# A change to a kernel

A Trainium2 kernel in raw Bass. Each change is traced through the code before it is run; then its result is given, and at the end why.

## The inputs

The reference program's inputs, by name, type and shape:

~~~text
L0_attn_a_x: float32 [8, 256, 128]
L0_attn_a_Mq: float32 [128, 512]
L0_attn_a_Mk: float32 [128, 512]
L0_attn_a_Mv: float32 [128, 128]
L0_attn_b_wq: float32 [128, 128]
L0_attn_b_w_down: float32 [128, 64]
L0_attn_b_wk_up: float32 [64, 128]
L0_attn_b_wv_up: float32 [64, 128]
L0_attn_b_wo: float32 [128, 128]
L0_ffn_w_gate: float32 [128, 8]
L0_ffn_b_gate: float32 [8]
L0_ffn_W1: float32 [8, 128, 512]
L0_ffn_b1: float32 [8, 512]
L0_ffn_W2: float32 [8, 512, 128]
L0_ffn_b2: float32 [8, 128]
~~~

## The kernel

This version passes the check below. Parts that the changes do not touch are left out, as marked.

~~~python
from contextlib import ExitStack
import numpy as np
import concourse.bass as bass
from concourse import mybir
ALU = mybir.AluOpType
ACT = mybir.ActivationFunctionType
AX = mybir.AxisListType
F32 = mybir.dt.float32
BF16 = mybir.dt.bfloat16
I32 = mybir.dt.int32
U32 = mybir.dt.uint32
P = 128
D = 128
B = 8
T = 256
NT = B * T // P
EPS = 1e-5
HA = 8
KA = 64
VA = D // HA
RT = T // HA
SCALE_A = 1.0 / 8.0
NE = 8
MLP = 512
MC = MLP // P
SLOTS = NT + NE - 1
REGION = NT * P
ROWS = NE * REGION + (SLOTS - NT) * P
W = D + 1
CHUNKS = -(-ROWS * W // (P * P))
TURN = 6
HB = 16
DB = D // HB
LAT = 64
PAGE = 32
NPG = T // PAGE
SCALE_B = float(1.0 / np.sqrt(np.float32(DB)))
MASKED = -1e30
class Chain:
    def __init__(self, eng, sem):
        self.eng, self.sem, self.base, self.k = eng, sem, 0, 0
    def inc(self, ins):
        ins.then_inc(self.sem, 1)
        self.k += 1
    def wait(self):
        self.eng.wait_ge(self.sem, self.base + self.k)
    def link(self, ins):
        self.inc(ins)
        self.wait()
    def restart(self, base):
        self.base, self.k = base, 0
def build(nc, x_in, Mq_in, Mk_in, Mv_in, wq_in, wdown_in, wkup_in, wvup_in, wo_in,
          wg_in, bg_in, W1_in, b1_in, W2_in, b2_in, cst_in, sel_in, out, xs_dram):
    with ExitStack() as ctx:
        def sb(name, shape, dt=F32):
            return ctx.enter_context(nc.sbuf_tensor(name, shape, dt))
        def sem(name):
            return ctx.enter_context(nc.semaphore(name))
# ... lines 59 to 63 left out
        def const(name):
            a, b = CST[name]
            return cst[:, a:b]
# ... lines 67 to 75 left out
        QT = sb("QT", [P, 2, HA, P])
        keys = sb("keys", [P, 2 * 2 * 4 * HA * RT])
        KH = keys[:, 0:2 * 4 * HA * RT].rearrange("p (a s j i) -> p a s j i", a=2, s=4, i=RT)
        Va = sb("Va", [P, 2, 2, HA * VA])
        E = sb("E", [P, 4, 2, 2, T])
# ... lines 81 to 84 left out
        OT = sb("OT", [P, 2, 2, 4, RT])
# ... lines 86 to 121 left out
        xg = sb("xg", [P, 2, W])
        token = sb("token", [P, TURN, 1], U32)
        xgT = sb("xgT", [D, 2, P])
        W1s = sb("W1s", [D, 2, MLP])
        hT = sb("hT", [P, 2, MC, P])
        yo = sb("yo", [P, 2, D])
        yg = sb("yg", [P, NT, W])
        sel = sb("sel", [P, HB, P], BF16)
# ... lines 130 to 156 left out
        pb = [ctx.enter_context(nc.psum_tensor(f"bank{i}", [P, 512], F32)) for i in range(4)]
        S4 = ctx.enter_context(nc.psum_tensor("S4", [P, 4, 512], F32))
        S = [S4[:, 0:2, :], S4[:, 2:4, :]]
# ... lines 160 to 180 left out
        for n in range(2):
            ffn.append({k: sem(f"f{n}_{k}") for k in
                        ("logits", "chain", "chain1", "chain2", "exp", "counts", "rank", "totals", "pos", "go",
                         "table", "padded", "scat0", "scat1",
                         "in0", "in1", "xt", "xgT", "w", "h", "hTa", "hTd", "y", "yo",
                         "out0", "out1", "x")})
        gathered = [sem(f"gathered{c}") for c in range(B)]
# ... lines 188 to 198 left out
        flat = nc.dram_tensor("rows", (CHUNKS * P * P,), F32).ap()
        rows = flat[0:ROWS * W].rearrange("(r w) -> r w", w=W)
        y_dram = xs_dram
        block = ctx.enter_context(nc.Block())
        copies = [(sel[:, 4 * k:4 * k + 4, :], yg[:, 4 * k:4 * k + 4, 0:D]) for k in range(4)]
# ... lines 204 to 208 left out
        def own(n, c):
            return n == 3 or (n == 1 and isinstance(c, int) and c >= B - 2)
        def normed(n, c, p):
            if own(n, c):
                return yg[:, 2 * c:2 * c + 2, 0:D]
            return xnb[:, p, :, 0:D]
        def rows_of(n, c, p):
            if own(n, c):
                return yg[:, 2 * c:2 * c + 2, :]
            return xnb[:, p, :, :]
        def waits(eng, s, value):
            if not isinstance(value, int) or value > 0:
                eng.wait_ge(s, value)
        def live(tile):
            return not isinstance(tile, int) or 0 <= tile < SLOTS
        def there(b):
            return not isinstance(b, int) or 0 <= b < B
        def b_rounds(eng, round_):
            for b in (-1, 0):
                round_(b, b % 2)
            with eng.Fori(0, 2) as h:
                round_(h * 2 + 1, 1)
                round_(h * 2 + 2, 0)
            for b in range(5, B + 1):
                round_(b, b % 2)
        def router_at(b, point):
            return {(5, 0): 1, (6, 0): 2, (7, 0): 3, (7, 1): 4, (7, 2): 5, (7, 3): 6, (8, 0): 7}.get(
                (b, point) if isinstance(b, int) else None)
        def b_parts(eng, chain, p, k):
            def part(i, k):
                m = ((0, 2, 5), (0, 1, 4))[i][k]
                return (qs, ks)[i][:, p, :, :, 8 * m:8 * m + 8].rearrange("p u h d -> p (u h) d")
            def view(t, i):
                return t[:, i, :, :].rearrange("p u (h d) -> p (u h) d", d=DB)
            if k == 0:
                flat = [turn[:, j, :, :, :].rearrange("p i u c -> p (i u c)") for j in range(2)]
                chain.inc(eng.tensor_tensor(rest[:, :, :, :].rearrange("p i u c -> p (i u c)"), flat[0], flat[1], ALU.add))
            for i in range(2):
                if k == 0:
                    chain.inc(eng.tensor_tensor(part(i, 0), view(turn[:, 0, :, :, :], i), view(turn[:, 1, :, :, :], i),
                                                ALU.add))
                elif k == 1:
                    chain.inc(eng.tensor_tensor(part(i, 1), view(rest, i), part(i, 0), ALU.subtract))
# ... lines 252 to 255 left out
        def hidden(par, c):
            return S4[:, 2 * par + c // 2, (c % 2) * P:(c % 2 + 1) * P]
        def slot_steps(eng, step, last):
            held = None
            for s in range(-1, 3):
                held = step(s, s % TURN, held)
            each = TURN
            with eng.Fori(0, (SLOTS - 5) // each) as k:
                held = None
                for i in range(each):
                    held = step(k * each + (3 + i), (3 + i) % TURN, held)
            held = None
            for s in range(SLOTS - 2, last + 1):
                held = step(s, s % TURN, held)
        x_view = x_in.rearrange("b (u p) d -> p (b u) d", p=P)
        out_view = out.rearrange("b (u p) d -> p (b u) d", p=P)
        def ffn_return(eng, n, odd):
            f = ffn[n]
            eng.wait_ge(f["out0"], 16 * ((SLOTS + 1) // 2))
            eng.wait_ge(f["out1"], 16 * (SLOTS // 2))
            for c in range(odd, B, 2):
                eng.dma_start(yg[:, 2 * c:2 * c + 2, 0:D],
                              y_dram[c * T:(c + 1) * T, :].rearrange("(u p) d -> p u d", p=P)
                              ).then_inc(gathered[c], 16)
        @block.sync
        def _(sp):
# ... lines 282 to 303 left out
            def ffn_loads(n):
# ... lines 305 to 308 left out
                def load(s, par):
                    at = sp.value_load(row[0:1, bass.ds(s, 1)], min_val=0, max_val=ROWS - P)
                    waits(sp, f["xgT"], s - 1)
                    sp.dma_start(xg[:, par, :], rows[bass.ds(at, P), :]).then_inc(f[f"in{par}"], 16)
                load(0, 0)
                load(1, 1)
# ... lines 315 to 325 left out
        def evacuate_a(eng, p, i, bank):
            copy = eng.tensor_copy if eng.engine == mybir.EngineType.DVE else eng.copy
            j0 = 4 * bank
            if i == 0:
                src = pb[bank][:, :].rearrange("p (j t) -> p j t", j=4)
                if eng.engine == mybir.EngineType.DVE:
                    return eng.tensor_scalar(QT[:, p, j0:j0 + 4, :], src, SCALE_A, None, ALU.mult)
                return eng.mul(QT[:, p, j0:j0 + 4, :], src, SCALE_A)
            if i == 1:
# ... lines 335 to 340 left out
        def _(dve):
            def norm_stats(n, c, p):
                s = norm[n]
                for u in range(2):
                    dve.bn_stats(stat[:, p, u, :], x[:, bass.ds(c * 2 + u, 1), :].squeeze(1)).then_inc(s["stats"], 1)
                dve.wait_ge(s["stats"], c * 2 + 2)
                dve.sem_inc(s["go"], 1)
                for u in range(2):
                    last = dve.bn_aggr(mv[:, p, u, :], stat[:, p, u, :])
                last.then_inc(s["mv"], 1)
            def norm_apply(n, c, p):
# ... lines 352 to 365 left out
                for u in range(2):
                    last = dve.tensor_scalar(normed(n, c, p)[:, u, :], x[:, bass.ds(c * 2 + u, 1), :].squeeze(1),
                                             mv[:, p, u, 0:1], rstd[:, p, u:u + 1], ALU.subtract, ALU.mult)
                if n == 1 and not own(n, c):
                    last = dve.tensor_copy(xnb[:, p, :, D:D + 1],
                                           const("tokens")[:, bass.ds(c * 2, 2)].unsqueeze(2))
                last.then_inc(s["xn"], 1)
            def route_logits(n, c, p, bank):
# ... lines 374 to 377 left out
                chain.link(dve.tensor_tensor(lg[:, :, :], bank[:, 0:2 * NE].rearrange("p (t e) -> p t e", e=NE),
                                             bg[:, :].unsqueeze(1).to_broadcast([P, 2, NE]), ALU.add))
                chain.link(dve.tensor_reduce(lmax[:, :], lg[:, :, :], AX.X, ALU.max))
                lmb = lmax[:, :].unsqueeze(2).to_broadcast([P, 2, NE])
                chain.inc(dve.tensor_tensor(lsub[:, bass.ds(c * 2, 2), :], lg[:, :, :], lmb, ALU.subtract))
                chain.link(dve.tensor_tensor(cand[:, :, :], lg[:, :, :], lmb, ALU.is_equal))
                chain.link(dve.tensor_tensor(cand[:, :, :], cand[:, :, :],
# ... lines 385 to 388 left out
                assert chain.k == 7
                dve.tensor_tensor(pair[:, :], onehot[:, 0, :], onehot[:, 1, :], ALU.add).then_inc(f["counts"], 1)
            def route_places(n, c, p, bank):
                f = ffn[n]
                chain = Chain(dve, f["chain2"])
                chain.restart(c * 5)
                dve.wait_ge(f["rank"], c + 1)
                chain.link(dve.tensor_tensor(place[:, 0, :], bank[:, 2 * NE:3 * NE], const("region"), ALU.add))
                chain.link(dve.tensor_tensor(place[:, 1, :], place[:, 0, :], onehot[:, 0, :], ALU.add))
                chain.link(dve.tensor_tensor(mine[:, :, :], place[:, :, :], onehot[:, :, :], ALU.mult))
                chain.link(dve.tensor_reduce(pos_f[:, :], mine[:, :, :], AX.X, ALU.add))
                last = dve.tensor_copy(pos[:, bass.ds(c * 2, 2)], pos_f[:, :])
                if not own(2 * n + 1, c):
                    last = dve.tensor_copy(posb[:, p, :], pos_f[:, :])
                last.then_inc(f["pos"], 1)
                chain.link(dve.tensor_tensor(sofar[:, :], sofar[:, :], pair[:, :], ALU.add))
                assert chain.k == 5
            def router_first(n, h):
                if there(h - 2): route_logits(n, h - 2, h % 2, pb[3])
            def router_second(n, h):
                if there(h - 2): route_places(n, h - 2, h % 2, pb[3])
            def a_norm(c):
                if there(c): norm_apply(0, c, c % 2)
                if there(c + 1):
                    dve.wait_ge(x_loaded[(c + 1) // 2], 16)
                    norm_stats(0, c + 1, (c + 1) % 2)
# ... lines 415 to 422 left out
            def a_evacuate(b, p, i):
                dve.wait_ge(a_proj, b * 5 + 2 * i + 1)
                evacuate_a(dve, p, i, 0).then_inc(a_evd, 1)
# ... lines 426 to 461 left out
            def a_recip(g, q):
                dve.wait_ge(a_exp, g + 1)
                dve.reciprocal(rden[:, q, :], den[:, q, :]).then_inc(a_rden, 1)
            def a_outT(g, q):
                dve.wait_ge(a_av, g + 1)
                dve.tensor_copy(OT[:, :, :, q, :], pb[2][:, 0:128].rearrange("p (h j i) -> p h j i", h=2, j=2)
                                ).then_inc(a_ot, 1)
            def a_add(b, bank=pb[3]):
                dve.wait_ge(a_f, b + 1)
                xs = x[:, bass.ds(b * 2, 2), :]
                dve.tensor_tensor(xs, xs, bank[:, 0:256].rearrange("p (h c) -> p h c", h=2), ALU.add
                                  ).then_inc(a_x, 1)
            for i in range(3):
# ... lines 475 to 486 left out
            for hp in range(4):
                a_step(7, hp, 1, True, False)
            a_recip(31, 3)
            a_outT(30, 2)
# ... lines 491 to 499 left out
            def ffn_table(n):
# ... lines 501 to 504 left out
                link(dve.tensor_tensor(above[:, :, :], pb[3][:, 3 * NE:4 * NE].unsqueeze(2).to_broadcast([P, NE, NT]),
                                       const("steps").unsqueeze(1).to_broadcast([P, NE, NT]), ALU.is_gt))
                link(dve.tensor_reduce(tiles[:, 0, :], above[:, :, :], AX.X, ALU.add))
                link(dve.tensor_tensor_scan(tiles[:, 1, :], const("ones")[:, 0:NE], tiles[:, 0, :], 0.0,
                                            ALU.mult, ALU.add))
                chain.inc(dve.tensor_tensor(past[:, :, :],
                                            const("slots").unsqueeze(2).to_broadcast([P, SLOTS, NE]),
                                            tiles[:, 1, :].unsqueeze(1).to_broadcast([P, SLOTS, NE]), ALU.is_ge))
                link(dve.tensor_scalar(skip[:, :], tiles[:, 0, :], -float(P), float(REGION), ALU.mult, ALU.add))
                chain.inc(dve.tensor_reduce(expert_f[:, :], past[:, :, :], AX.X, ALU.add))
                link(dve.tensor_tensor(skipped[:, :, 0:NE - 1], past[:, :, 0:NE - 1],
                                       skip[:, 0:NE - 1].unsqueeze(1).to_broadcast([P, SLOTS, NE - 1]), ALU.mult))
                chain.inc(dve.tensor_scalar(expert[:, :], expert_f[:, :], float(NE - 1), None, ALU.min))
                link(dve.tensor_reduce(row_f[:, :], skipped[:, :, 0:NE - 1], AX.X, ALU.add))
                dve.scalar_tensor_tensor(out=row[:, :], in0=const("slots"), scalar=float(P), in1=row_f[:, :],
                                         op0=ALU.mult, op1=ALU.add).then_inc(f["table"], 1)
            def ffn_pads(n):
                f = ffn[n]
                chain = Chain(dve, f["padded"])
                link = chain.link
                chain.inc(dve.tensor_tensor(ends[:, :], pb[3][:, 3 * NE:4 * NE], const("region"), ALU.add))
                link(dve.tensor_tensor(at_row[:, :], row_f[:, :], const("within"), ALU.add))
                link(dve.tensor_tensor(passed[:, :, :], at_row[:, :].unsqueeze(2).to_broadcast([P, SLOTS, NE]),
                                       ends[:, :].unsqueeze(1).to_broadcast([P, SLOTS, NE]), ALU.is_ge))
                link(dve.tensor_reduce(n_passed[:, :], passed[:, :, :], AX.X, ALU.add))
                link(dve.scalar_tensor_tensor(out=pad[:, :], in0=expert_f[:, :], scalar=float(NE - 1),
                                              in1=n_passed[:, :], op0=ALU.min, op1=ALU.is_lt))
                link(dve.tensor_tensor(pad[:, :], pad[:, :], const("padding"), ALU.mult))
            def ffn_weights(n):
                f = ffn[n]
                chain = Chain(dve, f["chain"])
                chain.restart(9)
                dve.wait_ge(f["exp"], 2)
                chain.link(dve.tensor_reduce(route_p[:, 1, :], lexp[:, :, :], AX.X, ALU.add))
                chain.link(dve.reciprocal(route_p[:, 0, :], route_p[:, 1, :]))
            def ffn_tiles(n):
                f = ffn[n]
                dve.wait_ge(f["table"], 1)
                def step(s, turn_at, held):
                    par, before, e = turn_at % 2, held, None
                    if live(s - 1) and before is None:
                        before = dve.value_load(expert[0:1, bass.ds(s - 1, 1)], min_val=0, max_val=NE - 1)
                    if live(s):
                        e = dve.value_load(expert[0:1, bass.ds(s, 1)], min_val=0, max_val=NE - 1)
                    if live(s + 1):
                        dve.wait_ge(f["xt"], s + 2)
                        waits(dve, f["h"], s)
                        dve.tensor_tensor(token[:, (turn_at + 1) % TURN, :], xg[:, 1 - par, D:D + 1],
                                          pad[:, bass.ds(s + 1, 1)], ALU.max)
                        dve.tensor_copy(xgT[:, 1 - par, :], pb[0][:, 0:P]).then_inc(f["xgT"], 1)
                    if live(s):
                        dve.wait_ge(f["h"], s + 1)
                        waits(dve, f["y"], s - 1)
                        for c in range(MC // 2, MC):
                            last = dve.tensor_scalar(hT[:, par, c, :], hidden(par, c),
                                                     b1[:, bass.ds(e, 1), c:c + 1].squeeze(1), 0.0, ALU.add, ALU.max)
                        last.then_inc(f["hTd"], 1)
                    if live(s - 1):
                        dve.wait_ge(f["y"], s)
                        if isinstance(s, int):
                            waits(dve, f[f"out{1 - par}"], 16 * ((s - 1) // 2))
                        else:
                            dve.wait_ge(f[f"out{1 - par}"], (s - 1 - (1 - par)) * 8)
                        dve.tensor_tensor(yo[:, 1 - par, :], pb[2 - par][:, 0:D], b2[:, bass.ds(before, 1), :].squeeze(1),
                                          ALU.add).then_inc(f["yo"], 1)
                    return e
                slot_steps(dve, step, SLOTS)
            def ffn_add(n, c):
                f = ffn[n]
                dve.wait_ge(gathered[c], 16 * n + 16)
                for t in (2 * c, 2 * c + 1):
                    dve.scalar_tensor_tensor(out=x[:, t, :], in0=yg[:, t, 0:D], scalar=route_p[:, 0, t:t + 1],
                                             in1=x[:, t, :], op0=ALU.mult, op1=ALU.add).then_inc(f["x"], 1)
            dve.wait_ge(ffn[0]["chain1"], 7 * B)
            dve.sem_inc(ffn[0]["exp"], 1)
# ... lines 580 to 596 left out
            def b_kT(b, p, i):
                dve.wait_ge(bs["tk"], b * 2 + i + 1)
                src = pb[0][0:64, :].bitcast(BF16).rearrange("p (n t) -> p n t", n=4)
                dve.tensor_copy(kT[0:64, p, 4 * i:4 * i + 4, 0, :], src).then_inc(bs["kT"], 1)
            def b_repeat(b, p):
                dve.wait_ge(bs["split"], b + 1)
                waits(dve, bs["tk"], b * 2 - 2)
                for t, hi, mid in ((qs, (0, 1), (2, 3)), (ks, (0, 2), (1, 3))):
                    v = t[:, p, :, :, :].rearrange("p u h c -> p (u h) c")
                    dst = v[:, :, 8 * hi[1]:8 * hi[1] + 32].rearrange("p n (m d) -> p n m d", d=8)[:, :, 0:4:3, :]
                    dve.tensor_copy(dst, v[:, :, 0:8].unsqueeze(2).to_broadcast([P, 2 * HB, 2, 8]))
                    last = dve.tensor_copy(v[:, :, 8 * mid[1]:8 * mid[1] + 8], v[:, :, 8 * mid[0]:8 * mid[0] + 8])
                last.then_inc(bs["rep"], 1)
            def b_max(b, q):
                if q == 0:
                    waits(dve, bs["ms"], b)
                for d in range(2):
                    h0 = 4 * q + 2 * d
                    dve.wait_ge(bs["s"], (b * 4 + q) * 3 + d + 1)
                    dve.tensor_reduce(nm[:, 1, h0:h0 + 2], pb[2 + d][:, :].rearrange("p (h k) -> p h k", h=2),
                                      AX.X, ALU.max, negate=True).then_inc(bs["max"], 1)
                dve.wait_ge(bs["s"], (b * 4 + q) * 3 + 3)
                dve.tensor_reduce(nm[:, 0, 4 * q:4 * q + 4], S4[:, 3, :].rearrange("p (h k) -> p h k", h=4),
                                  AX.X, ALU.max, negate=True).then_inc(bs["max"], 1)
            def b_normal(b, u):
                dve.wait_ge(bs["on"], b * 2 + u + 1)
                o = pb[1][:, :].rearrange("p (h r) -> p h r", r=32)
                dve.reciprocal(rsum[:, u, :], o[:, :, DB]).then_inc(bs["rsum"], 1)
                dve.wait_ge(bs["rsum"], b * 2 + u + 1)
                waits(dve, bs["at"], b)
                dve.tensor_tensor(att[:, u, :].rearrange("p (h d) -> p h d", d=DB), o[:, :, 0:DB],
                                  rsum[:, u, :].unsqueeze(2).to_broadcast([P, HB, DB]), ALU.mult
                                  ).then_inc(bs["att"], 1)
            def b_turn_q(b):
                dve.wait_ge(bs["p1"], b + 1)
                if not isinstance(b, int) or b > 1:
                    dve.wait_ge(bs["split"], b)
                b_turn(b, 0, lambda u: pb[0][:, u * D:(u + 1) * D], bs["turnq"])
            def b_turn_k(b):
                dve.wait_ge(bs["p2"], b + 1)
                b_turn(b, 1, lambda u: pb[0][:, 2 * u * D:(2 * u + 1) * D], bs["turnk"])
            def b_round(b, p):
# ... lines 639 to 682 left out
                if l:
                    dve.wait_ge(bs["y"], b)
                    xs = x[:, bass.ds((b - 1) * 2, 2), :]
                    dve.tensor_tensor(xs, xs, pb[1][:, 0:T].rearrange("p (u c) -> p u c", u=2), ALU.add
                                      ).then_inc(bs["x"], 1)
                if isinstance(b, int) and b >= 7:
# ... lines 689 to 695 left out
            def b_router(b, point, rounds, what):
                if isinstance(b, int) and b in rounds:
                    what(1, router_at(b, point))
# ... lines 699 to 729 left out
        def _(act):
            def norm_out(n, c, p, bank):
                s = norm[n]
                act.wait_ge(s["xt"], c + 1)
                if n % 2:
                    dst = xnTb[:, p, :, :]
                elif c < 2:
                    dst = xb[:, c, :].rearrange("p (u t) -> p u t", u=2)
                else:
                    dst = xnT[:, 2 * c:2 * c + 2, :]
                act.copy(dst, bank[:, 0:T].rearrange("p (t c) -> p t c", t=2)).then_inc(s["xnT"], 1)
            norm_out(0, 0, 0, pb[2])
            norm_out(0, 1, 1, pb[3])
            def a_evacuate(b, p, i):
                act.wait_ge(a_proj, b * 5 + 2 * i + 2)
                evacuate_a(act, p, i, 1).then_inc(a_eva, 1)
# ... lines 746 to 763 left out
                if isinstance(b, int) and 4 * b + hp + 2 < B:
                    norm_out(0, 4 * b + hp + 2, hp % 2, pb[3])
                if isinstance(b, int) and 4 * b + hp < len(copies):
                    if 4 * b + hp == 0:
                        act.wait_ge(loaded, 64)
                        act.wait_ge(sel_loaded, 16)
                    act.copy(*copies[4 * b + hp]).then_inc(copied, 1)
            for i in range(2):
                a_evacuate(0, 0, i)
            for b in range(3):
                for hp in range(4):
                    a_step(b, hp, b % 2, b > 0, True)
            with act.Fori(0, 2) as h:
                for hp in range(4):
                    a_step(h * 2 + 3, hp, 1, True, True)
                for hp in range(4):
                    a_step(h * 2 + 4, hp, 0, True, True)
            for hp in range(4):
                a_step(7, hp, 1, True, False)
            def ffn_exp(n):
                f = ffn[n]
                act.wait_ge(f["exp"], 1)
                act.activation(lexp[:, :, :], lsub[:, :, :], ACT.Exp).then_inc(f["exp"], 1)
            def ffn_tiles(n):
                f = ffn[n]
                act.wait_ge(f["table"], 1)
                def weights(s, par):
                    e = act.value_load(expert[0:1, bass.ds(s, 1)], min_val=0, max_val=NE - 1)
                    act.copy(W1s[:, par, :], W1[:, bass.ds(e, 1), :].squeeze(1)).then_inc(f["w"], 1)
                weights(0, 0)
                weights(1, 1)
                def step(s, turn_at, held):
                    par = turn_at % 2
                    if live(s):
                        e = act.value_load(expert[0:1, bass.ds(s, 1)], min_val=0, max_val=NE - 1)
                        act.wait_ge(f["h"], s + 1)
                        waits(act, f["y"], s - 1)
                        for c in range(MC // 2):
                            last = act.activation(hT[:, par, c, :], hidden(par, c), ACT.Relu,
                                                  bias=b1[:, bass.ds(e, 1), c:c + 1].squeeze(1))
                        last.then_inc(f["hTa"], 1)
                    if live(s) and live(s + 2):
                        weights(s + 2, par)
                slot_steps(act, step, SLOTS - 1)
            norm_out(1, 6, 0, pb[1])
            norm_out(1, 7, 1, pb[1])
            ffn_exp(0)
            ffn_tiles(0)
            ffn_return(act, 0, 1)
            def b_latent(b):
                act.wait_ge(bs["p1"], b + 1)
                waits(act, bs["p2"], b)
                act.copy(latT[:, :], pb[0][0:LAT, T:2 * T]).then_inc(bs["latT"], 1)
            def b_v(b, p):
                act.wait_ge(bs["p2"], b + 1)
                src = pb[0][:, :].rearrange("p (u i h d) -> p u i h d", u=2, i=2, d=DB)
                waits(act, bs["vb"], b - 1)
                act.copy(vst[:, p, :, :].rearrange("p u (h d) -> p u h d", d=DB), src[:, :, 1, :, :]).then_inc(bs["v"], 1)
            def b_qT(b, p, i):
                act.wait_ge(bs["tq"], b * 2 + i + 1)
                src = pb[0][:, :].bitcast(BF16).rearrange("p (n t) -> p n t", n=4)
                act.copy(qT[:, p, 4 * i:4 * i + 4, :], src).then_inc(bs["qT"], 1)
            def b_kT(b, p, i):
                act.wait_ge(bs["tk"], b * 2 + i + 1)
                src = pb[0][64:128, :].bitcast(BF16).rearrange("p (n t) -> p n t", n=4)
                act.copy(kT[64:128, p, 4 * i:4 * i + 4, 1, :], src).then_inc(bs["kTa"], 1)
            def b_exp(b, q):
                act.wait_ge(bs["st"], b * 4 + q + 1)
                waits(act, bs["pv"], b * 4 + q - 1)
                act.activation(Eb[:, q % 2, :, :], S4[:, 0:3, :], ACT.Exp, scale=SCALE_B).then_inc(bs["exp"], 1)
            def b_outT(b, p, q):
                act.wait_ge(bs["pv"], b * 4 + q + 1)
                act.copy(OTb[:, p, q, :], pb[1][:, 0:T]).then_inc(bs["ot"], 1)
            def b_round(b, p):
                n, nnn, c, l = there(b + 1), there(b + 3), there(b), there(b - 1)
                if n: b_qT(b + 1, 1 - p, 0)
                if router_at(b, 0) == 3: b_router(b, 0)
                if l: b_outT(b - 1, 1 - p, 3)
                if router_at(b, 0) in (2, 7): b_router(b, 0)
                if n: b_kT(b + 1, 1 - p, 0)
                if c: b_exp(b, 0)
                if router_at(b, 0) == 1: b_router(b, 0)
                b_router(b, 1)
                if n: b_qT(b + 1, 1 - p, 1)
                if c: b_exp(b, 1)
                if c: b_outT(b, p, 0)
                if n: b_kT(b + 1, 1 - p, 1)
                if c: b_exp(b, 2)
                b_router(b, 2)
                if nnn: b_latent(b + 3)
                if c: b_outT(b, p, 1)
                if nnn: b_v(b + 3, 1 - p)
                if c: b_outT(b, p, 2)
                if c: b_exp(b, 3)
                b_router(b, 3)
                if n:
                    act.wait_ge(bs["mt"], b + 2)
                    act.copy(mT[:, :, :], pb[2][:, 0:P].bitcast(BF16).rearrange("p (u t) -> p u t", u=2)
                             ).then_inc(bs["mT"], 1)
            def b_router(b, point):
                h = router_at(b, point)
                if h is not None:
                    norm_out(3, h - 1, (h - 1) % 2, pb[2])
            for c in range(B):
                norm_out(2, c, c % 2, pb[2 + c % 2])
                if c in (0, 2): b_latent(c // 2)
                if c in (1, 4): b_v(c // 3, c // 3)
            b_rounds(act, b_round)
            norm_out(3, B - 1, 1, pb[2])
            ffn_exp(1)
            ffn_tiles(1)
            ffn_return(act, 1, 1)
            for c in range(1, B, 2):
                act.wait_ge(ffn[1]["x"], 2 * c + 2)
                act.dma_start(out_view[:, 2 * c:2 * c + 2, :], x[:, 2 * c:2 * c + 2, :]).then_inc(stored, 16)
        @block.gpsimd
        def _(pool):
            pool.memset(zeros[:, :], 0.0).then_inc(pool_const, 1)
            pool.memset(consts[:, 0, :], EPS).then_inc(pool_const, 1)
            pool.memset(consts[:, 1, :], -0.5).then_inc(pool_const, 1)
            pool.memset(sofar[:, :], 0.0).then_inc(pool_const, 1)
            pool.memset(xnT[:, NT:NT + 2, :], 0.0).then_inc(pool_const, 1)
            pool.wait_ge(pool_const, 5)
            def inverse_deviation(n, c, p):
                s = norm[n]
                pool.wait_ge(s["mv"], c + 1)
                pool.tensor_tensor(rstd[:, p, :], mv[:, p, :, 1], consts[:, 0, :], ALU.add).then_inc(s["vareps"], 1)
                pool.wait_ge(s["vareps"], c + 1)
                pool.tensor_tensor(rstd[:, p, :], rstd[:, p, :], consts[:, 1, :], ALU.pow).then_inc(s["rstd"], 1)
            def scatter(n, c, p):
                f = ffn[n]
                pool.wait_ge(f["pos"], c + 1)
                pool.sem_inc(f["go"], 1)
                for u in range(2):
                    place = pos[:, 2 * c + u:2 * c + u + 1] if own(2 * n + 1, c) else posb[:, p, u:u + 1]
                    pool.indirect_dma_start(out=rows, out_offset=bass.IndirectOffsetOnAxis(place, 0),
                                            in_=rows_of(2 * n + 1, c, p)[:, u, :], in_offset=None).then_inc(f[f"scat{p}"], 16)
            for c in range(3):
                inverse_deviation(0, c, c % 2)
            pool.memset(Vb[:, :, :, :, :], 0.0).then_inc(bs["const"], 1)
            pool.memset(ms[:, :, :], 0.0).then_inc(bs["const"], 1)
            pool.wait_ge(bs["const"], 2)
            pool.memset(Vb[:, :, :, :, DB:DB + 1], 1.0).then_inc(bs["const"], 1)
            def a_stage(b, p):
                pool.tensor_tensor(xb[:, p, :].rearrange("p (u t) -> p u t", u=2), xnT[:, bass.ds(b * 2, 2), :],
                                   zeros[:, :].unsqueeze(1).to_broadcast([P, 2, P]), ALU.add).then_inc(a_xb, 1)
            def a_values(g, q, p, reuse):
                pool.wait_ge(a_rden, g + 1)
                if reuse:
                    pool.wait_ge(a_av, g - 3)
                v = Va[:, p, :, :].unsqueeze(1).to_broadcast([P, 2, 2, HA * VA])
                r = rden[:, q, :].rearrange("p (h c) -> p h c", h=2).unsqueeze(3).to_broadcast([P, 2, 2, HA * VA])
                pool.tensor_tensor(vs[:, q, :, :, :], v, r, ALU.mult).then_inc(a_vs, 1)
            def a_batch(b, p, lag, ahead):
                for hp in range(4):
                    if hp == 0:
                        pool.wait_ge(a_evd, b * 3 + 3)
                    if hp == (3 if isinstance(b, int) and b < 3 else 0) and ahead:
                        pool.wait_ge(a_proj, b * 5 + 5)
                        if isinstance(b, int):
                            pool.wait_ge(norm[0]["xnT"], b + 3)
                        a_stage(b + 2, p)
                    if isinstance(b, int) and 4 * b + hp + 3 < B:
                        inverse_deviation(0, 4 * b + hp + 3, (hp + 3) % 2)
                    a_values(b * 4 + hp, hp, p, lag)
                    if hp == 1 and there(b - 3):
                        scatter(0, b - 3, 1 - p)
                    if hp == 2 and there(b - 1):
                        inverse_deviation(1, b - 1, 1 - p)
            for b in range(3):
                a_batch(b, b % 2, b > 0, True)
            pool.wait_ge(slots_zero, 16)
            with pool.Fori(0, 2) as h:
                a_batch(h * 2 + 3, 1, True, True)
                a_batch(h * 2 + 4, 0, True, True)
            a_batch(7, 1, True, False)
            scatter(0, 5, 1)
            inverse_deviation(1, 7, 1)
            scatter(0, 6, 0)
            scatter(0, 7, 1)
            pool.wait_ge(ffn[0]["table"], 1)
            pool.memset(sofar[:, :], 0.0).then_inc(pool_const, 1)
            pool.wait_ge(a_scores, 4 * B)
            pool.memset(keys[:, :], 0.0).then_inc(bs["zero"], 1)
            def ffn_tiles(n):
                f = ffn[n]
                def step(s, turn_at, held):
                    if live(s):
                        pool.wait_ge(f["yo"], s + 1)
                        pool.sem_inc(f["go"], 1)
                        pool.indirect_dma_start(out=y_dram, out_offset=bass.IndirectOffsetOnAxis(token[:, turn_at, :], 0),
                                                in_=yo[:, turn_at % 2, :], in_offset=None
                                                ).then_inc(f[f"out{turn_at % 2}"], 16)
                slot_steps(pool, step, SLOTS - 1)
            ffn_tiles(0)
            for c in range(B):
                inverse_deviation(2, c, c % 2)
            def b_stage(b, p):
                pool.tensor_tensor(xb[:, p, :].rearrange("p (u t) -> p u t", u=2), xnT[:, bass.ds(b * 2, 2), :],
                                   zeros[:, :].unsqueeze(1).to_broadcast([P, 2, P]), ALU.add).then_inc(bs["xb"], 1)
            def b_split(b, p):
                chain = Chain(pool, bs["chain"])
                chain.restart((b - 1) * 9)
                pool.wait_ge(bs["turnq"], b + 1)
                pool.wait_ge(bs["turnk"], b + 1)
                if isinstance(b, int) and b == 1:
                    pool.wait_ge(bs["split"], 1)
                waits(pool, bs["tk"], b * 2 - 2)
                for k in range(3):
                    b_parts(pool, chain, p, k)
                assert chain.k == 9
                pool.sem_inc(bs["split"], 1)
            def b_maxima(b):
                chain = Chain(pool, bs["mchain"])
                chain.restart(b * 4)
                pool.wait_ge(bs["max"], b * 12 + 12)
                waits(pool, bs["mt"], b)
                parts = ms[:, :, 0:3 * HB].rearrange("p u (h k) -> p u h k", k=3)
                chain.link(pool.tensor_tensor(
                    parts[:, :, :, 0], nm[:, :, :], zeros[:, 0:2 * HB].rearrange("p (u h) -> p u h", u=2), ALU.add))
                chain.inc(pool.tensor_tensor(nmr[:, :, :], nm[:, :, :], parts[:, :, :, 0], ALU.subtract))
                chain.link(pool.tensor_tensor(parts[:, :, :, 1], nm[:, :, :], parts[:, :, :, 0], ALU.subtract))
                chain.link(pool.tensor_tensor(parts[:, :, :, 2], nmr[:, :, :], parts[:, :, :, 1], ALU.subtract))
                pool.sem_inc(bs["ms"], 1)
            def b_place_v(b, p):
                pool.wait_ge(bs["v"], b + 1)
                waits(pool, bs["pv"], b * 4 - 4)
                z = zeros[:, :].rearrange("p (h d) -> p h d", d=DB)
                for u in range(2):
                    last = pool.tensor_tensor(Vb[:, p, u, :, 0:DB], vst[:, p, u, :].rearrange("p (h d) -> p h d", d=DB), z,
                                              ALU.add)
                last.then_inc(bs["vb"], 1)
            def b_round(b, p):
                if isinstance(b, int) and b == 5:
                    for c in range(2):
                        inverse_deviation(3, c, c)
                if there(b + 1):
                    b_place_v(b + 1, 1 - p)
                if there(b + 2):
                    b_split(b + 2, p)
                if isinstance(b, int) and b in (5, 6):
                    inverse_deviation(3, b - 3, (b - 3) % 2)
                if there(b + 4):
                    pool.wait_ge(bs["latT"], b + 3)
                    b_stage(b + 4, p)
                if there(b + 1):
                    b_maxima(b + 1)
                if isinstance(b, int) and b == 6:
                    scatter(1, 0, 0)
                if isinstance(b, int) and b == 7:
                    inverse_deviation(3, 4, 0)
                    scatter(1, 1, 1)
                    inverse_deviation(3, 5, 1)
                    for c in (2, 3):
                        scatter(1, c, c % 2)
                    inverse_deviation(3, 6, 0)
                    scatter(1, 4, 0)
                if isinstance(b, int) and b == 8:
                    inverse_deviation(3, 7, 1)
                    scatter(1, 5, 1)
            pool.wait_ge(norm[2]["xnT"], B)
            pool.wait_ge(bs["latT"], 1)
            b_stage(2, 0)
            b_rounds(pool, b_round)
            for c in (6, 7):
                scatter(1, c, c % 2)
            ffn_tiles(1)
        @block.tensor
        def _(pe):
            def norm_transpose(n, c, p, bank):
                s = norm[n]
                pe.wait_ge(s["xn"], c + 1)
                if n % 2 == 0 and not (n == 0 and c < 2):
                    waits(pe, s["xnT"], c - (0 if n == 0 else 1))
                for u in range(2):
                    last = pe.transpose(bank[:, u * P:(u + 1) * P], normed(n, c, p)[:, u, :], ident)
                last.then_inc(s["xt"], 1)
            def logits(n, c, p, bank):
                pe.wait_ge(norm[2 * n + 1]["xnT"], c + 1)
                for u in range(2):
                    last = pe.matmul(bank[:, u * NE:(u + 1) * NE], xnTb[:, p, u, :], wg[:, :], start=True, stop=True)
                last.then_inc(ffn[n]["logits"], 1)
            def ranks(n, c, bank):
                f = ffn[n]
                pe.wait_ge(f["counts"], c + 1)
                waits(pe, f["chain2"], c * 5)
                pe.matmul(bank[:, 2 * NE:3 * NE], const("ones"), sofar[:, :], start=True, stop=False)
                pe.matmul(bank[:, 2 * NE:3 * NE], const("before"), pair[:, :], start=False, stop=True
                          ).then_inc(f["rank"], 1)
            def totals(n):
                f = ffn[n]
                pe.wait_ge(f["chain2"], 5 * B)
                pe.matmul(pb[3][:, 3 * NE:4 * NE], const("ones"), sofar[:, :], start=True, stop=True
                          ).then_inc(f["totals"], 1)
            pe.wait_ge(loaded, 64)
            norm_transpose(0, 0, 0, pb[2])
            norm_transpose(0, 1, 1, pb[3])
            def a_project(b, p, i, free):
                if i == 0:
                    if isinstance(b, int) and b < 2:
                        pe.wait_ge(norm[0]["xnT"], b + 1)
                    else:
                        pe.wait_ge(a_xb, b - 1)
                for bank in range(2 if i < 2 else 1):
                    if free and bank == 0:
                        pe.wait_ge(a_evd, b * 3 + i)
                    if free and bank == 1:
                        pe.wait_ge(a_eva, b * 2 + i)
                    dst = pb[bank]
                    if i < 2:
                        M = (Mq, Mk)[i]
                        for j in range(4):
                            for h in range(2):
                                jq = 4 * bank + j
                                last = pe.matmul(dst[64 * h:64 * h + 64, j * P:(j + 1) * P],
                                                 M[:, jq * KA:(jq + 1) * KA], xb[:, p, h * P:(h + 1) * P],
                                                 start=True, stop=True)
                    else:
                        for j in range(HA):
                            for g in range(4):
                                last = pe.matmul(dst[32 * g:32 * g + 32, 32 * j:32 * j + 32],
                                                 xb[:, p, j * RT:(j + 1) * RT],
                                                 Mv[:, :].rearrange("p (c g d) -> p c g d", c=2, g=4)[:, :, g, :],
                                                 start=True, stop=True)
                    last.then_inc(a_proj, 1)
            def a_values_out(g, q):
                pe.wait_ge(a_vs, g + 1)
                for h in range(2):
                    for c in range(2):
                        for jp in range(4):
                            last = pe.matmul(pb[2][32 * jp:32 * jp + 32, 64 * h:64 * h + 64],
                                             vs[:, q, h, c, 32 * jp:32 * jp + 32],
                                             E[:, q, h, c, 64 * jp:64 * jp + 64], start=(c == 0), stop=(c == 1))
                last.then_inc(a_av, 1)
            def a_final(b, bank=pb[3]):
                pe.wait_ge(a_ot, b * 4 + 4)
                for h in range(2):
                    for jj in range(2):
                        last = pe.matmul(bank[:, h * P:(h + 1) * P], OT[:, h, jj, :, :],
                                         const("pick")[:, jj * P:(jj + 1) * P], start=(jj == 0), stop=(jj == 1))
                last.then_inc(a_f, 1)
            def a_step(b, hp, p, lag, nxt):
                g = b * 4 + hp
                if hp >= 2 or lag:
                    pe.wait_ge(a_exp, g - 1)
                if hp == 0:
                    pe.wait_ge(a_evd, b * 3 + 3)
                    pe.wait_ge(a_eva, b * 2 + 2)
                for c in range(2):
                    for h in range(2):
                        rows = slice(64 * h, 64 * h + 64)
                        last = pe.matmul(S[hp % 2][:, h, c * T:(c + 1) * T],
                                         KH[rows, p, hp, 4 * c:4 * c + 4, :],
                                         QT[rows, p, :, hp * RT:(hp + 1) * RT], start=True, stop=True)
                last.then_inc(a_scores, 1)
                if nxt and hp < 3:
                    a_project(b + 1, 1 - p, hp, True)
                if hp == 2 and lag:
                    if there(b - 3):
                        pe.wait_ge(ffn[0]["pos"], b - 2)
                    if isinstance(b, int) and b == 1:
                        pe.wait_ge(norm[0]["xnT"], B)
                    a_final(b - 1)
                if hp >= 2 or lag:
                    if not (hp == 2 and not lag):
                        pe.wait_ge(a_ot, g - 2)
                    a_values_out(g - 2, (hp + 2) % 4)
                if hp == 0 and there(b - 3): logits(0, b - 3, 1 - p, pb[3])
                if hp == 1 and there(b - 3): ranks(0, b - 3, pb[3])
                if hp == 3 and there(b - 2) and nxt:
                    pe.wait_ge(a_x, b)
                    norm_transpose(1, b - 2, p, pb[3])
                if not nxt:
                    if hp == 1: norm_transpose(1, 5, 1, pb[1])
                    if hp == 2: logits(0, 5, 1, pb[0])
                    if hp == 3: ranks(0, 5, pb[0])
                if isinstance(b, int) and 4 * b + hp + 2 < B:
                    norm_transpose(0, 4 * b + hp + 2, hp % 2, pb[3])
            pe.wait_ge(pool_const, 5)
            for i in range(3):
                a_project(0, 0, i, i > 0)
            for b in range(3):
# ... lines 1146 to 1153 left out
            for hp in range(4):
                a_step(7, hp, 1, True, False)
            pe.wait_ge(a_ot, 30)
            a_values_out(30, 2)
# ... lines 1158 to 1172 left out
            def ffn_tiles(n):
                f = ffn[n]
                pe.wait_ge(f["table"], 1)
                def step(s, turn_at, held):
                    par = turn_at % 2
                    first = isinstance(s, int) and s == 0
                    e = None
                    if live(s - 1):
                        e = pe.value_load(expert[0:1, bass.ds(s - 1, 1)], min_val=0, max_val=NE - 1)
                    def fetch():
                        if isinstance(s, int):
                            pe.wait_ge(f[f"in{1 - par}"], 16 * ((s + 1) // 2 + 1))
                        else:
                            pe.wait_ge(f[f"in{1 - par}"], (s + 1 - (1 - par)) * 8 + 16)
                        waits(pe, f["xgT"], s + 1)
                        pe.transpose(pb[0][:, 0:P], xg[:, 1 - par, 0:D], ident).then_inc(f["xt"], 1)
                    if live(s + 1) and not first:
                        fetch()
                    if live(s):
                        pe.wait_ge(f["w"], s + 1)
                        pe.wait_ge(f["xgT"], s + 1)
                        waits(pe, f["hTa"], s - 1)
                        waits(pe, f["hTd"], s - 1)
                        for c in range(MC):
                            last = pe.matmul(hidden(par, c), W1s[:, par, c * P:(c + 1) * P], xgT[:, par, :],
                                             start=True, stop=True)
                        last.then_inc(f["h"], 1)
                    if first:
                        fetch()
                    if live(s - 1):
                        pe.wait_ge(f["hTa"], s)
                        pe.wait_ge(f["hTd"], s)
                        waits(pe, f["yo"], s - 2)
                        for c in range(MC):
                            last = pe.matmul(pb[2 - par][:, 0:D], hT[:, 1 - par, c, :],
                                             W2[:, bass.ds(e, 1), c, :].squeeze(1), start=(c == 0), stop=(c == MC - 1))
                        last.then_inc(f["y"], 1)
                slot_steps(pe, step, SLOTS)
            ffn_tiles(0)
            def b_q(b, p):
                if isinstance(b, int) and b < 2:
                    pe.wait_ge(norm[2]["xnT"], b + 1)
                else:
                    pe.wait_ge(bs["xb"], b - 1)
                for u in range(2):
                    pe.matmul(pb[0][:, u * D:(u + 1) * D], xb[:, p, u * P:(u + 1) * P], wq[:, :], start=True, stop=True)
                pe.matmul(pb[0][0:LAT, T:2 * T], wdown[:, :], xb[:, p, :], start=True, stop=True).then_inc(bs["p1"], 1)
            def b_kv(b):
                pe.wait_ge(bs["latT"], b + 1)
                pe.wait_ge(bs["turnq"], b + 1)
                for u in range(2):
                    last = pe.matmul(pb[0][:, 2 * u * D:2 * (u + 1) * D], latT[:, u * P:(u + 1) * P], wkv[:, :],
                                     start=True, stop=True)
                last.then_inc(bs["p2"], 1)
            def b_transpose(src, p, i, done):
                dst = pb[0][:, :].bitcast(BF16)
                for n in range(4):
                    for u in range(2):
                        last = pe.transpose(dst[:, n * T + u * P:n * T + (u + 1) * P],
                                            src[:, p, u, 2 * (4 * i + n):2 * (4 * i + n) + 2, :]
                                            .rearrange("p h c -> p (h c)"), identb[:, :])
                last.then_inc(done, 1)
            def b_tq(b, p, i):
                if i == 0:
                    pe.wait_ge(bs["rep"], b + 1)
                b_transpose(qs, p, i, bs["tq"])
            def b_tk(b, p, i):
                pe.wait_ge(bs["qT"], b * 2 + i + 1)
                b_transpose(ks, p, i, bs["tk"])
# ... lines 1242 to 1257 left out
            def kT_there(b, i):
                pe.wait_ge(bs["kT"], b * 2 + i + 1)
                pe.wait_ge(bs["kTa"], b * 2 + i + 1)
            def b_scoresT(b, p, q):
# ... lines 1262 to 1264 left out
                for d in range(2):
                    for h in range(2):
                        n, hh = 2 * q + d, 4 * q + 2 * d + h
                        dst = S4[:, d, h * T:(h + 1) * T]
                        pe.matmul(dst, kT[:, p, n, h, 0:P], qT[:, p, n, :], start=True, stop=False)
                        pe.matmul(dst, sel[:, hh, :], mT[:, :, :], start=False, stop=True)
                        dst = S4[:, 2, (2 * d + h) * P:(2 * d + h + 1) * P]
                        pe.matmul(dst, kT[:, p, n, h, P:T], qT[:, p, n, P:T], start=True, stop=False)
                        last = pe.matmul(dst, sel[:, hh, :], mT[:, 1, :], start=False, stop=True)
                last.then_inc(bs["st"], 1)
            def b_values(b, p, q):
                if q == 0:
                    pe.wait_ge(bs["vb"], b + 1)
                pe.wait_ge(bs["exp"], b * 4 + q + 1)
                for h in range(4):
                    pe.matmul(pb[1][32 * h:32 * h + 32, 0:T], Vb[:, p, 0, 4 * q + h, :],
                              Eb[:, q % 2, h // 2, (h % 2) * T:(h % 2 + 1) * T], start=True, stop=False)
                for h in range(4):
                    last = pe.matmul(pb[1][32 * h:32 * h + 32, P:T], Vb[:, p, 1, 4 * q + h, :],
                                     Eb[:, q % 2, 2, h * P:(h + 1) * P], start=False, stop=True)
                last.then_inc(bs["pv"], 1)
            def b_natural(b, p, u):
                if u == 0:
                    pe.wait_ge(bs["ot"], b * 4 + 4)
                for q in range(4):
                    last = pe.transpose(pb[1][:, q * P:(q + 1) * P], OTb[:, p, q, u * P:(u + 1) * P], ident)
                last.then_inc(bs["on"], 1)
            def b_round(b, p):
# ... lines 1293 to 1311 left out
                b_router(b, 0, (5, 6), router_second)
                if n and router_at(b, 0) is not None:
                    pe.wait_ge(norm[3]["xnT"], router_at(b, 0))
                    waits(pe, ffn[1]["pos"], router_at(b, 0) - 1)
# ... lines 1316 to 1379 left out
            def router_second(h):
                if there(h - 2):
                    ranks(1, h - 2, pb[3])
            def b_router(b, point, rounds, what):
                if isinstance(b, int) and b in rounds:
                    what(router_at(b, point))
# ... lines 1386 to 1405 left out
def _constants():
    i = np.arange(P)
    cols = {}
    cols["ident"] = np.eye(P)
    cols["pick"] = np.concatenate([np.eye(P) * ((i // VA) % 2 == jj)[:, None] for jj in range(2)], 1)
    inv = 1.0 / 10000.0 ** (np.arange(0, DB, 2, dtype=np.float32) / DB)
    ang = np.outer(np.arange(T, dtype=np.float32), inv)
    cos, sin = np.repeat(np.cos(ang), 2, 1), np.repeat(np.sin(ang), 2, 1)
    sin[:, 0::2] *= -1
    page = np.arange(T)[:, None] // PAGE
    pages = np.arange(NPG)[None, :]
    zero = np.zeros((T, 8))
    qmask = np.concatenate([np.where(page < pages, MASKED, 0.0), zero], 1)
# ... lines 1419 to 1421 left out
    cols["order"] = np.tile(NE - np.arange(NE), (P, 1))
    cols["region"] = np.tile(REGION * np.arange(NE), (P, 1))
    cols["steps"] = np.tile(P * np.arange(NT), (P, 1))
    cols["slots"] = np.tile(np.arange(SLOTS), (P, 1))
    cols["tokens"] = P * np.arange(NT)[None, :] + np.arange(P)[:, None]
    cols["within"] = P * np.arange(SLOTS)[None, :] + np.arange(P)[:, None]
    cols["padding"] = B * T + cols["within"]
    cols["ones"] = np.ones((P, P))
    cols["before"] = np.triu(np.ones((P, P)), 1)
    return cols
def _select():
    s = np.zeros((P, HB, P), np.float32)
    for h in range(HB):
        s[3 * h:3 * h + 3, h, :] = 1.0
    return s.reshape(P, HB * P)
CST, NCST = {}, 0
# ... lines 1438 to 1440 left out
_INS = ["L0_attn_a_x", "L0_attn_a_Mq", "L0_attn_a_Mk", "L0_attn_a_Mv", "L0_attn_b_wq", "L0_attn_b_w_down",
        "L0_attn_b_wk_up", "L0_attn_b_wv_up", "L0_attn_b_wo", "L0_ffn_w_gate", "L0_ffn_b_gate", "L0_ffn_W1",
        "L0_ffn_b1", "L0_ffn_W2", "L0_ffn_b2"]
def kernel(**inputs):
    import concourse.bacc as _bacc
    from concourse.bass_utils import run_bass_kernel_spmd as _run
    nc = _bacc.Bacc("TRN2", target_bir_lowering=False, num_devices=1)
    arrays = {f"in_{n}": np.ascontiguousarray(inputs[n]) for n in _INS}
    arrays["in_constants"] = np.concatenate(list(_constants().values()), 1).astype(np.float32)
    arrays["in_select"] = _select()
    args = [nc.dram_tensor(n, a.shape, mybir.dt.from_np(a.dtype), kind="ExternalInput").ap()
            for n, a in arrays.items()]
    out = nc.dram_tensor("out_0", (B, T, D), F32, kind="ExternalOutput").ap()
    xs = nc.dram_tensor("slots", (ROWS, D), F32).ap()
# ... lines 1455 to 1458 left out
~~~

## The check

Each version is built for the chip and then run in the instruction-level simulator with its race detector on. The run must end, and the outputs must be finite and agree with the reference within bounds. A version can fail by a data race, a semaphore race, a deadlock, NaN or inf, wrong values, a read of memory that it has not written, or a refusal by the build. The simulator fills memory that was never written with NaN and refuses most reads of bytes that still belong to an earlier tile.

## Change 1, to the kernel above

~~~diff
--- before.py
+++ after.py
@@ -952,7 +952,7 @@
                         pool.wait_ge(f["yo"], s + 1)
                         pool.sem_inc(f["go"], 1)
                         pool.indirect_dma_start(out=y_dram, out_offset=bass.IndirectOffsetOnAxis(token[:, turn_at, :], 0),
-                                                in_=yo[:, turn_at % 2, :], in_offset=None
+                                                in_=yo[:, turn_at % 2, :], in_offset=None, compute_op=ALU.add
                                                 ).then_inc(f[f"out{turn_at % 2}"], 16)
                 slot_steps(pool, step, SLOTS - 1)
             ffn_tiles(0)
~~~

### Trace

1. The diff has one hunk, in the Pool engine's `ffn_tiles` step. The indirect scatter of `yo[:, turn_at % 2, :]` into `y_dram` gains `compute_op=ALU.add`. Touched: DRAM tensor `slots` (`y_dram = xs_dram`, ROWS x D, fp32), the `yo` slots, the `token` offsets and `out0`/`out1`. No semaphore value, shape or index changes.

2. Is the operand legal? The DMA is issued from `pool`. The Trainium skill's DMA page ties per-element accumulate to the software path on GpSimd, which is this queue. Source and destination are both F32, so no cast arises, and each row is 128 x 4 = 512 bytes. The hardware rules shown do not support a refusal.

3. Are the destination indices unique within one DMA? `token` is `max(xg[:, 1 - par, D:D + 1], pad[:, s + 1])`. A real row has its token number in column D, from `const("tokens")`, 0..2047. A pad row gets `B * T + within`, 2048 + 128*s + p. For s = 0 the pads reach at most 2175; for s = 1, 2176..2303; for s = 22, 4864..4991. ROWS = 8*2048 + 7*128 = 17280, so all are in bounds. Real tokens occur once and pads are distinct per slot, so no index repeats.

4. Do the two scatters in flight now race as read-modify-writes? DVE waits before reusing a `yo` slot: `waits(dve, f[f"out{1 - par}"], 16 * ((s - 1) // 2))`. At s = 3 it wants 16 on `out0` before rewriting slot 0, so tiles 0 and 1 may be in flight together. Accumulates lose data only when they meet on the same bytes. By step 3 tiles 0 and 1 name disjoint rows, in middle trips such as s = 9 and 10 too. At the tail, tiles 21 and 22 are again disjoint. No real overlap appears.

5. What does an accumulate need that a copy does not? It reads each destination row first. Who writes `y_dram` before tile 0 of layer 0? The token scatter writes `out=rows`, and `rows` is `flat[0:ROWS * W]`, where `flat = nc.dram_tensor("rows", ...)`. That is a different tensor from `xs = nc.dram_tensor("slots", (ROWS, D), F32)`. Among the printed lines, `y_dram` is written only by the Pool scatter itself and read only by `ffn_return`.

6. Could `pool.wait_ge(slots_zero, 16)` stand for a clearing of `y_dram`? It comes before batches 3 to 7, the first of which issues `scatter(0, 0, ...)` into `rows`, so it guards that destination. `CHUNKS * P * P` also pads `flat` to whole P x P pieces of ROWS * W, which suits a bulk clear of `flat`. The clearing DMA itself is not printed, so this purpose is inferred. No printed line clears `slots`.

7. Taking `slots` as unwritten, tile s = 0 of layer 0 adds a finite `yo` row to the NaN fill. The row in `y_dram` becomes NaN. `ffn_return` waits for out0 at 16*12 = 192 and out1 at 16*11 = 176 (tiles 0,2..22 and 1,3..21), which the scatters still supply. It then loads `y_dram[c * T:(c + 1) * T, :]` into `yg`. `ffn_add` multiplies by `route_p` and adds to `x`: NaN for every token, and so in `out`.

8. Could an unseen clear of `slots` rescue the version? `ffn_tiles(1)` scatters into the same `y_dram` with the same token rows. Token 0 would hold y0 from layer 0, and layer 1 would leave y0 + y1 there. `ffn_add(1, 0)` would add route weight times y0 + y1. A second clear between `ffn_return(…, 0, …)` and the Pool's first layer-1 scatter into `y_dram` would be needed. The passing copy form has no use for one and none is printed. Even with one initial clear the result stays wrong, but finite.

9. Do waits or counts hang? Each scatter still adds 16, `f["go"]` is unchanged, and `gathered[c]` still reaches 16 and then 32. Nothing in the handshake moves.

10. Weighing: the first fault met is the accumulate onto `slots` rows that no printed line has written. Since unwritten memory is a NaN fill, this should show as NaN on the way into `yg` and `x`; a simulator that flags the destination read itself would name the same fault as an unwritten read. The layer-1 double count comes later and would give finite wrong values only if `slots` started at zero. The forecast is NaN, on every schedule.

Verdict before the run: it produces NaN or inf (chance of passing: 3 in 100).

### Result

The version produced NaN or inf.

~~~text
NonfiniteError: slots has 32768 nan elements, 100%
~~~

## Trying a fix

Step 7 found this fault: 32768 elements is 256 x 128, one `ffn_return` slice of `slots`, all NaN because the added `compute_op` summed onto unwritten rows. A repair that keeps the accumulate can zero those rows, and by step 8 again between the layers.

~~~diff
--- before.py
+++ after.py
@@ -200,4 +200,8 @@
         rows = flat[0:ROWS * W].rearrange("(r w) -> r w", w=W)
         y_dram = xs_dram
+        def clear_y(eng, n):
+            eng.wait_ge(slots_zero, 16 * n + 16)
+            eng.dma_start(y_dram[0:(NT + SLOTS) * P, :].rearrange("(k p) d -> p k d", p=P),
+                          zeros[:, :].unsqueeze(1).to_broadcast([P, NT + SLOTS, D])).then_inc(slots_zero, 16)
         block = ctx.enter_context(nc.Block())
         copies = [(sel[:, 4 * k:4 * k + 4, :], yg[:, 4 * k:4 * k + 4, 0:D]) for k in range(4)]
@@ -808,4 +812,6 @@
             norm_out(1, 6, 0, pb[1])
             norm_out(1, 7, 1, pb[1])
+            act.wait_ge(pool_const, 5)
+            clear_y(act, 0)
             ffn_exp(0)
             ffn_tiles(0)
@@ -871,4 +877,7 @@
             b_rounds(act, b_round)
             norm_out(3, B - 1, 1, pb[2])
+            for c in range(B):
+                act.wait_ge(gathered[c], 16)
+            clear_y(act, 1)
             ffn_exp(1)
             ffn_tiles(1)
@@ -955,4 +964,5 @@
                                                 in_=yo[:, turn_at % 2, :], in_offset=None, compute_op=ALU.add
                                                 ).then_inc(f[f"out{turn_at % 2}"], 16)
+                pool.wait_ge(slots_zero, 16 * n + 32)
                 slot_steps(pool, step, SLOTS - 1)
             ffn_tiles(0)
~~~

Each clear covers 39 x 128 = 4992 rows, and Pool waits for 32, then 48, on the existing `slots_zero`. The second clear follows every `gathered` load. Waiting for the previous count before each clear keeps the shared semaphore ordered. New risks are a left-out line that uses `slots_zero` differently, the broadcast source, and a detector that objects to two disjoint accumulates in flight. The printed wait for 16 makes the first unlikely. Chance of passing: 78 in 100.

The patched version passed the check.

The run confirms that zeroing `slots` before each layer's scatters into it cures the NaN with the accumulate kept; the patched version was not run on a chip. No run tested the two clears apart, so the need for the second rests on the code. Pool's first scatter of `yo` into `y_dram` in each layer now also waits for a clear. Sharing `slots_zero` leans on left-out lines that raise it to 16, and the pass bears that out.

## Why change 1 failed

An accumulate reads its destination and writes it later, as the Trainium skill's DMA page says, so every destination row whose sum is used later needs a defined start value, zero here, before each pass. Here those are the token rows, 0 to 2047; `ffn_return` never loads the pad rows above them. Before the change the plain scatter overwrote each token row, which made both the unwritten `slots` and its reuse by layer 1 harmless. A chip, not run, would be harmed too: it would add leftover DRAM contents in layer 0, and even from zeros layer 1 would add to layer 0's rows.

The trace in hindsight. The forecast was right. Step 7 decided it, with step 5 showing that `rows` and `slots` are different tensors. Steps 6 and 8 leaned on unprinted lines about a clearing of `slots`; the fully NaN read settles that no clear had reached those elements. Step 10 left open a report as an unwritten read; the message came as nonfinite data instead. The layer-1 double count of step 8 was never reached in the failing run, and the patched version removes it by a second clear, made once layer 0's rows have been loaded.

To carry over. When a scatter or DMA store gains an accumulate, find who initialises every destination row whose sum is used later, before the first accumulate, and whether a second pass that should start afresh reuses the same rows without a clear between.
